# A change to a kernel

A Trainium2 kernel in raw Bass. Each change is traced through the code before it is run; then its result is given, and at the end why.

## The inputs

From the reference program:

~~~python
kernel_name = 'mk_vit_tower_cls_d2_tok_img1024_r4_85823e'
~~~

The reference program's inputs, by name, type and shape:

~~~text
x: float32 [8, 256, 64, 2]
cls_tok: float32 [1, 1, 256]
L0_tok_log_dt: float32 [256]
L0_tok_inv_A_real: float32 [256, 64]
L0_tok_A_imag: float32 [256, 64]
L0_tok_B_ri: float32 [256, 64, 2]
L0_attn_W_qkv: float32 [256, 768]
L0_attn_b_qkv: float32 [768]
L0_attn_W_proj: float32 [256, 256]
L0_attn_b_proj: float32 [256]
L0_ffn_Wr: float32 [256, 8]
L0_ffn_W1: float32 [8, 256, 384]
L0_ffn_W2: float32 [8, 384, 256]
L0_ffn_W3: float32 [8, 256, 384]
L1_attn_in_proj_w: float32 [768, 256]
L1_attn_in_proj_b: float32 [768]
L1_attn_out_proj_w: float32 [256, 256]
L1_attn_out_proj_b: float32 [256]
L1_attn_Qp_w: float32 [64, 256]
L1_attn_Qp_b: float32 [64]
L1_attn_Kp_w: float32 [64, 256]
L1_attn_Kp_b: float32 [64]
L1_attn_Vp_w: float32 [256, 256]
L1_attn_Vp_b: float32 [256]
L1_attn_lam: float32 []
L1_attn_ff1_w: float32 [1024, 256]
L1_attn_ff1_b: float32 [1024]
L1_attn_ff2_w: float32 [256, 1024]
L1_attn_ff2_b: float32 [256]
L1_attn_ln1_g: float32 [256]
L1_attn_ln1_b: float32 [256]
L1_attn_ln2_g: float32 [256]
L1_attn_ln2_b: float32 [256]
L1_ffn_w_gate: float32 [704, 256]
L1_ffn_w_up: float32 [704, 256]
L1_ffn_w_down: float32 [256, 704]
~~~

## The kernel

This version passes the check below. Parts that the changes do not touch are left out, as marked.

~~~python
import math
from contextlib import ExitStack
import concourse.bass as bass
from concourse import mybir
ALU = mybir.AluOpType
ACT = mybir.ActivationFunctionType
AX = mybir.AxisListType
F32 = mybir.dt.float32
I32 = mybir.dt.int32
ds = bass.ds
P = 128
BATCH = 8
HID = 256
SEQ = 256
NST = 64
TOK = HID + 1
KC = SEQ // P
TILES = BATCH * 2 + 1
CLS = TILES - 1
LN_EPS = 1e-5
class Steps:
    def __init__(self, eng, sem, per_unit=0):
        self.eng, self.sem, self.per = eng, sem, per_unit
        self.base, self.before, self.n = 0, 0, 0
    def begin(self):
        self.before, self.n = self.base + self.n, 0
    def unit(self, u):
        self.base, self.n = self.before + u * self.per, 0
    def end(self):
        assert self.n == self.per, (self.sem, self.n, self.per)
    def after(self, units):
        self.base, self.n = self.before + units * self.per, 0
    def __call__(self, ins):
        ins.then_inc(self.sem, 1)
        self.n += 1
        return self.base + self.n
    def wait(self):
        self.eng.wait_ge(self.sem, self.base + self.n)
# ... lines 39 to 49 left out
def bc(ap, axis, count):
    ap = ap.unsqueeze(axis)
    shape = list(ap.shape)
    shape[axis] = count
    return ap.broadcast_to(shape)
# ... lines 55 to 57 left out
def accurate_exp(nc, s, x, n, p):
    ts, stt = nc.vector.tensor_scalar, nc.vector.scalar_tensor_tensor
# ... lines 60 to 63 left out
    s(ts(p, n, ROUND_BIASED, None, ALU.subtract))
    s.wait()
    s(stt(x, p, -LN2_HIGH, x, ALU.mult, ALU.add))
    s.wait()
    s(stt(x, p, -LN2_LOW, x, ALU.mult, ALU.add))
# ... lines 69 to 72 left out
    for k in range(6, 0, -1):
        s(stt(p, p, 1.0 / math.factorial(k), x, ALU.add, ALU.mult))
        s.wait()
    s(stt(x, p, 1.0, n, ALU.add, ALU.mult))
    s.wait()
def tokenizer(nc, mem, io, loads, sem, sb, pb):
# ... lines 79 to 84 stand in the diff
    zero = sb("tk_zero", [P, SEQ])
    C = sb("tk_c", [P, 2, BATCH, P])
    B2 = sb("tk_b", [P, 2, P])
    E = sb("tk_e", [P, 3, 2, P])
    frequency = sb("tk_f", [P, P])
# ... lines 90 to 120 stand in the diff
                sp.dma_start(dst, src).then_inc(fetched, 16)
            sp.wait_ge(pst, 2)
            sp.dma_start(x_rows.rearrange("(t p) l -> p t l", p=P), bc(zero[:, :], 1, NT)).then_inc(emptied, 16)
            sp.wait_ge(cls_in, 16)
            sp.wait_ge(fetched, 16 * len(loads))
# ... lines 126 to 160 stand in the diff
            pool.wait_ge(eye, 1)
# ... lines 162 to 218 stand in the diff
            block_im(0, 0, True)
            block_im(1, 1, True)
            with pool.Fori(1, BLOCKS // 2) as i:
                for p in range(2):
                    block_im(2 * i + p, p, False)
        @block.vector
# ... lines 225 to 232 stand in the diff
            s(stt(zi, frequency[:, :], 0.5, dt, ALU.mult, ALU.mult))
            s.wait()
            s(tt(zi2, zi, zi, ALU.mult))
            s(ts(u, zr, -1.0, 1.0, ALU.mult, ALU.add))
            s(ts(v, zr, 1.0, None, ALU.add))
            s.wait()
            s(tt(den, u, u, ALU.mult))
            s(tt(num, u, v, ALU.mult))
            s.wait()
            s(tt(den, den, zi2, ALU.add))
            s(tt(num, num, zi2, ALU.subtract))
            s.wait()
# ... lines 245 to 305 stand in the diff
            block_re(1, 1, True)
            with dve.Fori(1, BLOCKS // 2) as i:
                for p in range(2):
                    block_re(2 * i + p, p, False)
            for g in range(0, 8, 2):
                dve.wait_ge(t_ps, g + 1)
                for q in range(2):
                    nc.vector.tensor_copy(
                        h[:, q:2 * BATCH:2, :].rearrange("p c (a b) -> p c a b", b=NB)[:, :, :, 4 * g:4 * g + 4],
# ... lines 315 to 335 stand in the diff
            products(0, 0, True)
            products(1, 1, True)
# ... lines 338 to 363 stand in the diff
    if isinstance(t, int):
        src, m, r = h[:, t, :], mv[:, t, 0:1], rstd[:, t:t + 1]
    else:
        src, m, r = h[:, ds(t, 1), :], mv[:, ds(t, 1), 0], rstd[:, ds(t, 1)]
    return nc.vector.tensor_scalar(out, src, m, r, ALU.subtract, ALU.mult)
def logit(c):
    return math.log(c / (1 - c))
def band_steps(nc, s, S, T):
    ts = nc.vector.tensor_scalar
    s(ts(T[0], S, logit(0.1), 0.2, ALU.is_ge, ALU.mult))
    s(ts(T[1], S, logit(0.25), 0.7, ALU.is_ge, ALU.mult))
    s(ts(T[2], S, logit(0.85), 0.5, ALU.is_gt, ALU.mult))
    s(ts(T[3], S, logit(0.95), 0.5, ALU.is_gt, ALU.mult))
    s.wait()
def banded_scores(nc, s, S, T):
    tt, stt = nc.vector.tensor_tensor, nc.vector.scalar_tensor_tensor
    s(stt(T[0], T[0], 0.1, T[1], ALU.add, ALU.add))
    s(tt(T[2], T[2], T[3], ALU.add))
    s.wait()
    s(tt(T[0], T[0], T[2], ALU.add))
    s.wait()
    s(tt(S, S, T[0], ALU.mult))
    s.wait()
def banded_attention(nc, mem, w, loads, sem, sb, pb):
    h, ident = mem["h"], mem["ident"]
# ... lines 389 to 398 left out
    S = sb("ba_s", [P, 2, 2, TOK])
    T = sb("ba_t", [P, 4, 2, TOK])
# ... lines 401 to 407 left out
    hb = sb("ba_hb", [P, 2, 2, SEQ])
    qm = sb("ba_qm", [P, KC, BATCH, BATCH])
    ptc = sb("ba_ptc", [P, 3, BATCH])
    oTc = sb("ba_oTc", [P, KC, BATCH])
    ps = pb("ba_ps", [P, 8, 512])
# ... lines 413 to 423 stand in the diff
            for dst, src in loads:
                sp.dma_start(dst, src).then_inc(z["fetched"], 16)
            sp.wait_ge(z["fetched"], 16 * len(loads))
        @block.gpsimd
# ... lines 428 to 435 stand in the diff
                    pool.wait_ge(z["k_ps"], u - 1)
                nc.gpsimd.tensor_copy(xT[:, p, :, 0:1], xTc[:, :, ds(u, 1)]).then_inc(z["xc_ready"], 1)
            def with_bias(u, p):
                if not isinstance(u, int):
                    pool.wait_ge(z["h_done"], u - 1)
                nc.gpsimd.tensor_tensor(hb[:, p], h[:, ds(2 * u, 2), :], bc(w["bp"][:, :], 1, 2), ALU.add
                                        ).then_inc(z["hb_ready"], 1)
# ... lines 443 to 448 stand in the diff
                    with_bias(2 * i + p, p)
            pool.wait_ge(z["qk_sb"], 4 * BATCH)
            s(nc.gpsimd.tensor_tensor(qm[:, :, :, :], bc(qc[:, :, :], 3, BATCH),
                                      bc(mem["eye8"][:, :, :], 1, KC), ALU.mult))
# ... lines 453 to 455 left out
        def _(act):
            act.wait_ge(z["xct_ps"], 1)
            nc.scalar.activation(xTc[:, :, :], ps[:, YB, 0:KC * BATCH].rearrange("p (k b) -> p k b", k=KC),
                                 ACT.Copy).then_inc(z["xct_sb"], 1)
            def queries(u, p):
                act.wait_ge(z["x_ps"], u + 1)
                nc.scalar.activation(xT[:, p, :, 1:TOK], ps[:, XB, :].rearrange("p (k t) -> p k t", k=KC),
                                     ACT.Copy).then_inc(z["xt_ready"], 1)
                act.wait_ge(z["q_ps"], u + 1)
                for m in range(KC):
                    nc.scalar.activation(qT[:, p, m, :], ps[:, QB + m, 0:TOK], ACT.Identity,
                                         bias=w["bqk"][:, m:m + 1]).then_inc(z["qk_sb"], 1)
                    nc.scalar.activation(qc[:, m, ds(u, 1)], ps[:, QB + m, 0:1], ACT.Identity,
                                         bias=w["bqk"][:, m:m + 1])
            def keys(u):
                act.wait_ge(z["k_ps"], u + 1)
# ... lines 472 to 474 left out
            def probs(u):
                act.wait_ge(z["pt_ps"], u + 1)
                nc.scalar.activation(pt[:, :, :], ps[:, KB, :].rearrange("p (c q) -> p c q", c=2), ACT.Copy
                                     ).then_inc(z["pt_sb"], 1)
            def turned_out(u):
                act.wait_ge(z["ot_ps"], u + 1)
                nc.scalar.activation(oT[:, :, :], ps[:, KB + 1, :].rearrange("p (m q) -> p m q", m=KC),
                                     ACT.Copy).then_inc(z["ot_sb"], 1)
            def body(u, p, first, more):
                act.wait_ge(z["s_ps"], u + 1)
                nc.scalar.activation(S[:, p], ps[:, QB:QB + 2, 0:TOK], ACT.Copy, scale=SCALE
# ... lines 486 to 504 left out
            nc.scalar.activation(S[0:BATCH, 0, 0, :], ps[0:BATCH, QB, 0:TOK], ACT.Copy, scale=SCALE
# ... lines 506 to 510 left out
            nc.scalar.activation(ptc[:, 0:2, :], ps[:, KB, 0:2 * BATCH].rearrange("p (c b) -> p c b", c=2),
                                 ACT.Copy).then_inc(z["ptc_sb"], 1)
            nc.scalar.activation(ptc[0:1, 2, :], ps[0:1, KB, 2 * BATCH:3 * BATCH], ACT.Copy
                                 ).then_inc(z["ptc_sb"], 1)
            act.wait_ge(z["oc_ps"], 1)
            nc.scalar.activation(oTc[:, :, :], ps[:, VB, 0:KC * BATCH].rearrange("p (m b) -> p m b", m=KC),
                                 ACT.Copy).then_inc(z["oc_sb"], 1)
        @block.vector
# ... lines 519 to 525 stand in the diff
                    dve.wait_ge(z["x_ps"], u)
                normalise(nc, mem, 2 * u, xn[:, 0, :])
                normalise(nc, mem, 2 * u + 1, xn[:, 1, :]).then_inc(z["xn_ready"], 1)
            def values(u):
                dve.wait_ge(z["v_ps"], u + 1)
                tt(v[:, ds(u, 1), :, :] if not isinstance(u, int) else v[:, u],
                   ps[:, VB, :].rearrange("p (c d) -> p c d", c=2), bc(w["bv"][:, :], 1, 2), ALU.add
                   ).then_inc(z["v_sb"], 1)
                tt(vc[:, ds(u, 1), :], ps[:, CB, 0:SEQ], w["bv"][:, :], ALU.add).then_inc(z["v_sb"], 1)
            def output(u, p):
# ... lines 536 to 538 left out
                for t in range(2):
                    s(stt(on[:, t, :], vc[:, ds(u, 1), :], E[:, p, t, 0:1], ps[:, VB, t * SEQ:(t + 1) * SEQ],
# ... lines 541 to 546 left out
            def add(u, p):
                dve.wait_ge(z["y_ps"], u + 1)
                dve.wait_ge(z["hb_ready"], u + 1)
                s(tt(h[:, ds(2 * u, 2), :], hb[:, p], ps[:, YB, :].rearrange("p (t d) -> p t d", t=2), ALU.add))
                s.wait()
                dve.sem_inc(z["h_done"], 1)
                dve.sem_inc(z["y_free"], 1)
                for t in range(2):
                    s(nc.vector.bn_stats(mem["bn"][:, ds(2 * u + t, 1), :], h[:, ds(2 * u + t, 1), :]))
                s.wait()
            BAND, FINISH = 8, 8
            def body(u, p, first, more):
# ... lines 559 to 562 left out
                band_steps(nc, s, S[:, p], [T[:, j] for j in range(4)])
                if not first:
                    output(u - 1, 1 - p)
                banded_scores(nc, s, S[:, p], [T[:, j] for j in range(4)])
                nc.vector.tensor_reduce(nm[:, p, :], S[:, p], AX.X, ALU.max, negate=True
                                        ).then_inc(z["max_ready"], 1)
                if more:
                    values(u + 1)
                if not first:
                    add(u - 1, 1 - p)
# ... lines 573 to 579 stand in the diff
            output(BATCH - 1, 1)
            add(BATCH - 1, 1)
            dve.wait_ge(z["sc_sb"], 1)
            Sc = S[0:BATCH, 0, 0, :]
            for part in (band_steps, banded_scores):
                part(nc, s, Sc, [T[0:BATCH, j, 0, :] for j in range(4)])
# ... lines 586 to 593 left out
            s(tt(h[0:BATCH, CLS, :], h[0:BATCH, CLS, :], w["bp"][0:BATCH, :], ALU.add))
            s.wait()
            dve.wait_ge(z["yc_ps"], 1)
            s(tt(h[0:BATCH, CLS, :], h[0:BATCH, CLS, :], ps[0:BATCH, YB, 0:SEQ], ALU.add))
            s.wait()
            s(nc.vector.bn_stats(mem["bn"][:, CLS, :], h[:, CLS, :]))
            s.wait()
            aggregate(nc, mem)
        @block.tensor
        def _(pe):
            pe.wait_ge(z["xn_ready"], 1)
            for k in range(KC):
                last = nc.tensor.transpose(ps[:, YB, k * BATCH:(k + 1) * BATCH], xnc[0:BATCH, k * P:(k + 1) * P],
                                           ident[0:BATCH, 0:BATCH])
            last.then_inc(z["xct_ps"], 1)
            def turn(u):
                pe.wait_ge(z["xn_ready"], u + 2)
                for k in range(KC):
                    for t in range(2):
                        last = nc.tensor.transpose(ps[:, XB, k * 2 * P + t * P:k * 2 * P + (t + 1) * P],
                                                   xn[:, t, k * P:(k + 1) * P], ident[:, :])
# ... lines 615 to 667 left out
            def body(u, p, first, more):
# ... lines 669 to 690 left out
                if more:
                    features(u + 1, 1 - p, 3).then_inc(z["k_ps"], 1)
# ... lines 693 to 696 left out
            features(0, 0, 3).then_inc(z["k_ps"], 1)
# ... lines 698 to 709 left out
            for c in range(3):
                n, lo = (P, 1 + c * P) if c < 2 else (1, 0)
# ... lines 712 to 724 left out
            pe.wait_ge(z["oc_sb"], 1)
# ... lines 726 to 728 left out
            last.then_inc(z["yc_ps"], 1)
# ... lines 730 to 741 left out
XBUFS = 4
def routed_experts(nc, mem, w, d, loads, sem, sb, pb):
    h, ident = mem["h"], mem["ident"]
# ... lines 745 to 757 left out
    before = sb("ex_before", [P, P])
# ... lines 759 to 781 left out
    ps = pb("ex_ps", [P, 8, 512])
    LB, RB = 2, 3
    XB, GB, UB, TB, YB = 0, 2, 4, 6, 7
# ... lines 785 to 788 left out
    z = {n: sem("ex_" + n) for n in names}
    x_in = [sem("ex_x_in%d" % b) for b in range(XBUFS)]
    y_out = [sem("ex_y_out%d" % b) for b in range(3)]
    got_in = [sem("ex_got%d" % t) for t in range(TILES)]
    def rows_of(t):
        return BATCH if t == CLS else P
    with nc.Block() as block:
        @block.sync
        def _(sp):
            for dst, src in loads:
                sp.dma_start(dst, src).then_inc(z["fetched"], 16)
            sp.wait_ge(z["scattered"], 16 * 2 * TILES)
            def load(t):
                if t >= XBUFS:
                    sp.wait_ge(z["xt_ps"], t - XBUFS + 1)
                sp.dma_start(xin[:, t % XBUFS, :], x_rows[t * P:(t + 1) * P, :]).then_inc(x_in[t % XBUFS], 16)
# ... lines 805 to 811 left out
            sp.wait_ge(z["fetched"], 16 * len(loads))
        @block.gpsimd
        def _(pool):
            clear_spent(pool, mem)
            s = Steps(pool, z["pst"])
            reciprocal_deviation(nc, pool, mem, s)
            pool.sem_inc(z["norm_ready"], 1)
# ... lines 819 to 846 left out
        def _(act):
            cp = nc.scalar.activation
            for u in range(BATCH + 1):
# ... lines 850 to 853 left out
                cp(xs[:, u % 2, :, 0:cols], ps[:, XB + u % 2, :].rearrange("p (k t) -> p k t", k=KC)[:, :, 0:cols],
                   ACT.Copy).then_inc(z["xs_ready"], 1)
            act.wait_ge(z["d_ready"], 1)
            cp(wt[:, :, :], wt[:, :, :], ACT.Exp).then_inc(z["ex_ready"], 1)
# ... lines 858 to 863 left out
            def result(t):
# ... lines 865 to 867 left out
                cp(y[:, t % 3, :], ps[:, YB, 0:SEQ], ACT.Copy).then_inc(z["y_ready"], 1)
            turned(0)
            for t in range(NT):
                act.wait_ge(z["g_ps"], t + 1)
                if t >= 2:
                    act.wait_ge(z["hid_ready"], t - 1)
                cp(sl[:, t % 2, :], ps[:, GB + t % 2, 0:HD], ACT.Silu).then_inc(z["sl_ready"], 1)
# ... lines 875 to 880 left out
        def _(dve):
            tt, ts, stt = nc.vector.tensor_tensor, nc.vector.tensor_scalar, nc.vector.scalar_tensor_tensor
            s = Steps(dve, z["vst"])
            s(nc.vector.memset(lg[:, :, NE:NE + 6], LOW))
            s(nc.vector.memset(rep[:, :, 2:8], LOW))
            dve.wait_ge(z["norm_ready"], 1)
# ... lines 887 to 889 left out
            normalise(nc, mem, CLS, xn[:, CLS, :]).then_inc(z["xn_ready"], 1)
# ... lines 891 to 984 left out
        def _(pe):
            mm = nc.tensor.matmul
            def turn(u):
# ... lines 988 to 990 left out
                rows, tiles = (BATCH, 1) if u == BATCH else (P, 2)
# ... lines 992 to 1018 left out
            def turn_rows(t):
                pe.wait_ge(x_in[t % XBUFS], 16 * (t // XBUFS + 1))
# ... lines 1021 to 1026 left out
            def up(t, m, e):
                bank, done = ((GB, "g_ps"), (UB, "u_ps"))[m]
# ... lines 1029 to 1031 left out
                last.then_inc(z[done], 1)
# ... lines 1033 to 1065 left out
def fused_attention(nc, mem, w, loads, sem, sb, pb):
    ident, zt = mem["ident"], mem["z"]
    NH, DH, R, KEEP, FILL = 16, 16, 64, 51, 5
# ... lines 1069 to 1124 left out
    ps = pb("fa_ps", [P, 8, 512])
# ... lines 1126 to 1131 left out
    z = {n: sem("fa_" + n) for n in names}
    def image(t, u):
        return t[:, u] if isinstance(u, int) else t[:, ds(u, 1)]
    def f_before(u, s, first=False, more=True):
# ... lines 1136 to 1152 left out
    with nc.Block() as block:
        @block.sync
        def _(sp):
            for dst, src in loads:
                sp.dma_start(dst, src).then_inc(z["fetched"], 16)
            sp.wait_ge(z["fetched"], 16 * len(loads))
        @block.gpsimd
        def _(pool):
            clear_spent(pool, mem)
            s = Steps(pool, z["pst"])
# ... lines 1163 to 1167 left out
            pool.sem_inc(z["norm_ready"], 1)
# ... lines 1169 to 1180 left out
            pool.sem_inc(z["w_ready"], 1)
# ... lines 1182 to 1228 left out
            pool.wait_ge(z["xct_sb"], 1)
# ... lines 1230 to 1256 left out
        def _(act):
            cp = nc.scalar.activation
            act.wait_ge(z["norm_ready"], 1)
            cp(sg[:, 1:2], w["lam"][:, :], ACT.Exp, scale=-1.0).then_inc(z["ast"], 1)
            act.wait_ge(z["xct_ps"], 1)
            cp(xTc[:, :, :], ps[:, CB, 0:KC * BATCH].rearrange("p (k b) -> p k b", k=KC), ACT.Copy
               ).then_inc(z["xct_sb"], 1)
            act.wait_ge(z["w_ready"], 1)
# ... lines 1265 to 1291 left out
            def convert_keys(u, p, c):
                act.wait_ge(z["km_ready"], 4 * u + c + 1)
                cp(khl[0][:, p, c, 0:TOK], km[:, c % 2, :], ACT.Copy).then_inc(z["kh_done"], 1)
# ... lines 1295 to 1348 left out
            cp(pt2c[0:1, 2, :], ps[0:1, PB + 1, 2 * BATCH:3 * BATCH], ACT.Copy).then_inc(z["ptc_sb"], 1)
# ... lines 1350 to 1352 left out
            cp(ptc[0:1, 2, :], ps[0:1, PB, 2 * P:3 * P], ACT.Copy).then_inc(z["ptc_sb"], 1)
        @block.vector
        def _(dve):
            tt, ts, stt = nc.vector.tensor_tensor, nc.vector.tensor_scalar, nc.vector.scalar_tensor_tensor
            s = Steps(dve, z["vst"], 0)
# ... lines 1358 to 1369 left out
            dve.wait_ge(z["norm_ready"], 1)
            normalise(nc, mem, CLS, xnc[:, :]).then_inc(z["xn_ready"], 1)
# ... lines 1372 to 1511 left out
            dve.wait_ge(z["w_ready"], 1)
# ... lines 1513 to 1558 left out
            dve.wait_ge(z["yc_ps"], 1)
# ... lines 1560 to 1566 left out
        def _(pe):
# ... lines 1568 to 1572 left out
            last.then_inc(z["xct_ps"], 1)
            def front_step(u, name, before):
# ... lines 1575 to 1582 left out
                elif name[0] in "qkQK":
                    if name == "q0":
                        pe.wait_ge(z["xc_ready"], u + 1)
                        pe.wait_ge(z["w_ready"], 1)
# ... lines 1587 to 1600 left out
            def scores(u, sl, p, first):
# ... lines 1602 to 1610 left out
                for t in range(2):
# ... lines 1612 to 1615 left out
                    else:
                        c, j = divmod(sl - 1, 4)
                        rows = slice(32 * j, 32 * j + 2 * DH)
# ... lines 1619 to 1718 left out
            for n_done, (j, rows, src, bank, name, probs, width, out) in enumerate((
# ... lines 1720 to 1722 left out
                for c in range(3):
                    n, lo = (P, 1 + c * P) if c < 2 else (1, 0)
# ... lines 1725 to 1742 left out
            last.then_inc(z["yc_ps"], 1)
def feed_forward(nc, mem, w, weights, own, loads, sem, sb, pb):
    h, zt, ident, mv, bn = mem["h"], mem["z"], mem["ident"], mem["mv"], mem["bn"]
# ... lines 1746 to 1757 left out
    PARTS = TILES - 3
    NB = raw.shape[1] // PARTS
    wt, wm = (sb("ff_w" + n, [P, NB, BLK]) for n in "tm")
    wsc, wiv = (sb("ff_w" + n, [P, NB]) for n in ("sc", "iv"))
    ps = pb("ff_ps", [P, 8, 512])
    XB, HB, YB = 0, 2, 6
    names = ("norm_ready", "x_ready", "x_ps", "xt_ready", "xb_ready", "hid_ps", "hid_ready", "y_ps", "ag_ready",
             "dev_ready", "hb_ready", "h_done", "vst", "pst", "y_read", "fetched", "own_in", "f1_in", "f2_in", "w_scaled", "w_rounded", "dve_go", "pool_go")
    z = {n: sem("ff_" + n) for n in names}
# ... lines 1767 to 1774 left out
    with nc.Block() as block:
        @block.sync
        def _(sp):
# ... lines 1778 to 1781 left out
            for dst, src in loads:
                sp.dma_start(dst, src).then_inc(z["fetched"], 16)
            if loads:
                sp.wait_ge(z["fetched"], 16 * len(loads))
        @block.gpsimd
        def _(pool):
            clear_spent(pool, mem)
            s = Steps(pool, z["pst"])
            reciprocal_deviation(nc, pool, mem, s)
            pool.sem_inc(z["norm_ready"], 1)
            pool.wait_ge(z["own_in"], 16 * len(own))
            s.begin()
            def body(u, p):
# ... lines 1795 to 1798 left out
                else:
                    pool.wait_ge(z["h_done"], u - 1)
                nc.gpsimd.tensor_tensor(xb[:, p, :], x[:, p, :], w["c2"][:, :], ALU.add).then_inc(z["xb_ready"], 1)
                nc.gpsimd.tensor_tensor(hb[:, p, :], tile_of(h, u), w["b2"][:, :], ALU.add
                                        ).then_inc(z["hb_ready"], 1)
# ... lines 1804 to 1811 left out
                s(nc.gpsimd.tensor_tensor(dev[:, p:p + 1], dev[:, p:p + 1], mem["mhalf"][:, 0:1], ALU.pow))
# ... lines 1813 to 1843 left out
        def _(dve):
            s = Steps(dve, z["vst"])
            tt, ts = nc.vector.tensor_tensor, nc.vector.tensor_scalar
            def rows(u, p):
                s(ts(x[:, p, :], tile_of(zt, u), *((mv[:, u, 0:1], mem["rstd"][:, u:u + 1]) if isinstance(u, int)
                     else (mv[:, ds(u, 1), 0], mem["rstd"][:, ds(u, 1)])), ALU.subtract, ALU.mult))
# ... lines 1850 to 1855 left out
            def finish(u, p):
                dve.wait_ge(z["dev_ready"], u + 1)
                dve.wait_ge(z["hb_ready"], u + 1)
# ... lines 1859 to 1864 left out
                dve.sem_inc(z["h_done"], 1)
# ... lines 1866 to 1878 left out
            def body(u, p, first, more):
# ... lines 1880 to 1887 left out
                if has_part(u):
                    dve.wait_ge(z["fetched"], 16 * len(loads))
# ... lines 1890 to 1896 left out
            dve.wait_ge(z["norm_ready"], 1)
# ... lines 1898 to 1949 left out
    ts, tt = nc.vector.tensor_scalar, nc.vector.tensor_tensor
# ... lines 1951 to 1972 left out
def quantised_ffn(nc, mem, w, out, sem, sb, pb):
    h, ident = mem["h"], mem["ident"]
# ... lines 1975 to 1996 left out
    ps = pb("qf_ps", [P, 8, 512])
    XB, GB, TB, YB = 0, 1, 5, 7
# ... lines 1999 to 2001 left out
    z = {n: sem("qf_" + n) for n in names}
    def tiles(eng, body):
# ... lines 2004 to 2016 left out
        bank = ps[:, j % 8, :]
# ... lines 2018 to 2026 left out
    with nc.Block() as block:
        @block.sync
        def _(sp):
            with sp.Fori(0, BATCH) as b:
                sp.wait_ge(z["h_done"], 2 * b + 2)
                sp.dma_start(out[ds(b, 1), 1:TOK, :].rearrange("b (c p) l -> p (b c) l", p=P),
                             h[:, ds(2 * b, 2), :]).then_inc(z["stored"], 16)
            sp.wait_ge(z["h_done"], TILES)
            sp.dma_start(out[:, 0, :], h[0:BATCH, CLS, :]).then_inc(z["stored"], 16)
            sp.wait_ge(z["stored"], 16 * (BATCH + 1))
        @block.gpsimd
        def _(pool):
            clear_spent(pool, mem)
            s = Steps(pool, z["pst"])
            reciprocal_deviation(nc, pool, mem, s)
            pool.sem_inc(z["norm_ready"], 1)
            def rows(u, p):
# ... lines 2044 to 2061 left out
        def _(act):
            cp = nc.scalar.activation
# ... lines 2064 to 2069 left out
            def rows(u):
# ... lines 2071 to 2075 left out
            def hidden(u):
# ... lines 2077 to 2081 left out
                cp(hT[0:64, 5, :], ps[0:64, TB + 1, P:2 * P], ACT.Copy).then_inc(z["ht_ready"], 1)
# ... lines 2083 to 2097 left out
        def _(dve):
            tt, ts = nc.vector.tensor_tensor, nc.vector.tensor_scalar
            s = Steps(dve, z["vst"])
# ... lines 2101 to 2106 left out
            def rows(u, p):
# ... lines 2108 to 2111 left out
            def add(u):
# ... lines 2113 to 2116 left out
                dve.sem_inc(z["h_done"], 1)
# ... lines 2118 to 2136 left out
            dve.wait_ge(z["norm_ready"], 1)
# ... lines 2138 to 2144 left out
        def _(pe):
# ... lines 2146 to 2182 left out
            def project(u):
                pe.wait_ge(z["ht_ready"], u + 1)
                if not isinstance(u, int) or u:
                    pe.wait_ge(z["h_done"], u)
# ... lines 2187 to 2213 left out
def vision_tower(nc, d, out):
    with ExitStack() as top:
        stages = []
        def stage(build, *args):
            ctx, mine = ExitStack(), []
            def sem(name):
                mine.append(ctx.enter_context(nc.semaphore(name)))
                return mine[-1]
            mem["spent"] = stages[-1][0] if stages else []
            with ExitStack() as space:
                build(nc, mem, *args, sem, *allocators(space))
# ... lines 2225 to 2231 left out
        mem = {"h": keep("h", [P, TILES, SEQ]), "ident": keep("ident", [P, P]),
               "mv": keep("mv", [P, TILES, 2]), "bn": keep("bn", [P, TILES, 6]),
               "rstd": keep("rstd", [P, TILES]), "mhalf": keep("mhalf", [P, TILES]),
               "eye8": keep("eye8", [P, BATCH, BATCH])}
# ... lines 2236 to 2293 left out
def layouts(inputs):
# ... lines 2295 to 2304 left out
    def row_tiles(v):
        tiles = -(-v.shape[0] // P)
# ... lines 2307 to 2330 left out
def kernel(**inputs):
# ... lines 2332 to 2335 left out
    for name, v in layouts(inputs).items():
        shape = v.shape if v.ndim else (1,)
# ... lines 2338 to 2345 left out
~~~

## The check

Each version is built for the chip and then run in the instruction-level simulator with its race detector on. The run must end, and the outputs must be finite and agree with the reference within bounds. A version can fail by a data race, a semaphore race, a deadlock, NaN or inf, wrong values, a read of memory that it has not written, or a refusal by the build. The simulator fills memory that was never written with NaN and refuses most reads of bytes that still belong to an earlier tile. The race detector takes semaphore waits and drains, with what follows from them, as order. Queue order serves between TensorE's matmuls and transposes, except in the row-tile case below; on another engine it does not order a compute instruction's write after an earlier compute instruction's read, whatever the distance. It also counts as data races, when nothing orders them, two engines on one PSUM bank and 32-partition quadrant, reads included; two matmuls from different row tiles of one tiling mode into one bank and quadrant; and two Pool instructions in which different Q7 cores both read or both write the same 16 partitions, the cores being counted from each operand's start partition. A wait on an engine's compute instruction covers its earlier compute instructions. Most reads of SBUF or PSUM bytes last written under another tensor's name are refused, padding included.

## Change 1, to the kernel above

~~~diff
--- before.py
+++ after.py
@@ -79,6 +79,8 @@
     NB = 32
     NA = SEQ // NB
     HB = 16
+    HV = 5
+    HH = P // 2
     BLOCKS = P // HB
     x_ri, b_ri, inva, aimag, logdt, cls_tok, ident_in, x_rows = io
     h, ident = mem["h"], mem["ident"]
@@ -90,31 +92,41 @@
     decay, dt = E[:, 0, 0, :], E[:, 0, 1, :]
     V = sb("tk_v", [P, 12, P])
     G = sb("tk_g", [P, 2, BATCH, P])
-    Q = sb("tk_q", [P, 2, P, NB + 1])
+    Q = sb("tk_q", [P, 2, P, NB])
     PA = sb("tk_p", [P, 2, P, NA])
-    TR = sb("tk_tr", [P, 2, P * NB // 2])
-    TI = sb("tk_ti", [P, 2, P * NB // 2])
+    W16 = sb("tk_w", [P, 2, P])
+    TR = sb("tk_tr", [P, 2, BATCH * P])
+    TI = sb("tk_ti", [P, 2, BATCH * P])
     U = sb("tk_u", [P, 2, 2, HB, BATCH * NA])
     QB = sb("tk_qb", [P, 2, 2, HB, NB])
     KT = sb("tk_k", [P, NB, P])
     ps = pb("tk_ps", [P, 8, 512])
-    (loaded, vst, pst, w_ready, re_done, im_done, powers_v, powers_g, u_re, u_im, q_block,
-     k_ps, k_sb, t_ps, t_sb, stat, begun, cls_in, fetched, eye, emptied) = (sem("tk_" + n) for n in (
-        "loaded", "vst", "pst", "w_ready", "re_done", "im_done", "powers_v", "powers_g", "u_re",
-        "u_im", "q_block", "k_ps", "k_sb", "t_ps", "t_sb", "stat", "begun", "cls_in", "fetched", "eye", "emptied"))
-    levels = [(m, min(m, NB - m)) for m in (1, 2, 4, 8, 16)]
-    plevels = [(m, min(m, NA - 1 - m)) for m in (1, 2, 4)]
+    W = ps[:, 0, 0:2 * P].rearrange("p (q h) -> p q h", q=2)
+    BP = ps[:, 0, 2 * P:4 * P].rearrange("p (q h) -> p q h", q=2)
+    TP = ps[:, 2:4, :].rearrange("p a n -> p (a n)")
+    GP = ps[:, 4:8, :].rearrange("p a (c h) -> p (a c) h", h=P).rearrange("p (q c) h -> p q c h", q=2)
+    (loaded, x_in, vst, pst, chain, g_re, g_im, g_sb, g_ps, w16, powers16, powers_v, powers_p, powers_a, u_re, u_im,
+     u_act, q_block, k_ps, k_sb, t_ps, t_sb, begun, cls_in, fetched, eye, emptied) = (sem("tk_" + n) for n in (
+        "loaded", "x_in", "vst", "pst", "chain", "g_re", "g_im", "g_sb", "g_ps", "w16", "powers16", "powers_v",
+        "powers_p", "powers_a", "u_re", "u_im", "u_act", "q_block", "k_ps", "k_sb", "t_ps", "t_sb", "begun", "cls_in",
+        "fetched", "eye", "emptied"))
+    def grid(t, j):
+        return t[:, 0:t.shape[1] // j * j].rearrange("p (h j) -> p h j", j=j)
+    def block_out(p, r, lo, n):
+        return U[:, p, r, lo:lo + n].rearrange("p h (c a) -> p h c a", c=BATCH)[:, :, :, 1:NA]
+    def temporary(t, n):
+        return t[:, 0:n * BATCH * (NA - 1)].rearrange("p (h c a) -> p h c a", h=n, c=BATCH)
     with nc.Block() as block:
         @block.sync
         def _(sp):
             sp.dma_start(decay, inva).then_inc(loaded, 16)
-            sp.dma_start(frequency[:, :], aimag).then_inc(loaded, 16)
             for q in range(2):
                 sp.dma_start(E[q * NST:(q + 1) * NST, 0, 1, :],
                              logdt[q * P:(q + 1) * P].partition_broadcast(NST)).then_inc(loaded, 16)
-            sp.dma_start(B2[:, :, :], b_ri.rearrange("r p h -> p r h")).then_inc(loaded, 16)
-            sp.dma_start(C[:, :, :, :], x_ri.rearrange("r p c h -> p r c h")).then_inc(loaded, 16)
-            sp.dma_start(ident[:, :], ident_in).then_inc(loaded, 16)
+            sp.dma_start(frequency[:, :], aimag).then_inc(loaded, 16)
+            sp.dma_start(B2[:, :, :], b_ri.rearrange("r p h -> p r h")).then_inc(x_in, 16)
+            sp.dma_start(C[:, :, :, :], x_ri.rearrange("r p c h -> p r c h")).then_inc(x_in, 16)
+            sp.dma_start(ident[:, :], ident_in).then_inc(x_in, 16)
             sp.wait_ge(pst, 1)
             sp.dma_start(h[0:BATCH, CLS, :], cls_tok[0, 0, :].partition_broadcast(BATCH)).then_inc(cls_in, 16)
             for dst, src in loads:
@@ -126,35 +138,45 @@
             sp.wait_ge(emptied, 16)
         @block.scalar
         def _(act):
-            act.wait_ge(powers_v, 1)
-            act.wait_ge(powers_g, 1)
-            def block_powers(k, p, first):
-                if not first:
-                    act.wait_ge(k_ps, k - 1)
-                nc.scalar.activation(QB[:, p, :, :, :], Q[:, :, ds(k * HB, HB), 0:NB], ACT.Copy).then_inc(q_block, 1)
+            cp = nc.scalar.activation
+            act.wait_ge(g_im, 1)
+            cp(GP[:, 1], G[:, 1], ACT.Copy).then_inc(g_ps, 1)
+            act.wait_ge(g_re, 1)
+            cp(G[:, 0], GP[:, 0], ACT.Copy).then_inc(g_sb, 1)
+            act.wait_ge(g_sb, 1)
+            def first_step(k, p):
+                cp(U[:, p].rearrange("p r h (c a) -> p r h c a", c=BATCH)[:, :, :, :, 0],
+                   G[:, :, :, ds(k * HB, HB)].rearrange("p q c h -> p q h c"), ACT.Copy).then_inc(u_act, 1)
+            def block_powers(k, p):
+                cp(QB[:, p, :, :, :], Q[:, :, ds(k * HB, HB), :], ACT.Copy).then_inc(q_block, 1)
             def take(k, p):
                 act.wait_ge(k_ps, k + 1)
-                nc.scalar.activation(KT[:, :, ds(k * HB, HB)].rearrange("p b h -> p h b"),
-                                     ps[:, p, :].rearrange("p (h b) -> p h b", b=NB), ACT.Copy).then_inc(k_sb, 1)
-            block_powers(0, 0, True)
-            block_powers(1, 1, True)
+                cp(KT[:, :, ds(k * HB, HB)].rearrange("p b h -> p h b"),
+                   ps[:, p, :].rearrange("p (h b) -> p h b", b=NB), ACT.Copy).then_inc(k_sb, 1)
+            first_step(0, 0)
+            first_step(1, 1)
+            act.wait_ge(powers_v, 1)
+            act.wait_ge(powers_p, 1)
+            block_powers(0, 0)
+            block_powers(1, 1)
             with act.Fori(0, BLOCKS // 2 - 1) as i:
                 for p in range(2):
                     take(2 * i + p, p)
-                    block_powers(2 * i + p + 2, p, False)
+                    block_powers(2 * i + p + 2, p)
+                    first_step(2 * i + p + 2, p)
             for p in range(2):
                 take(BLOCKS - 2 + p, p)
             for g in range(1, 8, 2):
                 act.wait_ge(t_ps, g + 1)
                 for q in range(2):
-                    nc.scalar.activation(
-                        h[:, q:2 * BATCH:2, :].rearrange("p c (a b) -> p c a b", b=NB)[:, :, :, 4 * g:4 * g + 4],
-                        ps[:, g, :].rearrange("p (b q c a) -> p q c a b", b=4, q=2, c=BATCH)[:, q], ACT.Copy
-                    ).then_inc(t_sb, 1)
+                    cp(h[:, q:2 * BATCH:2, :].rearrange("p c (a b) -> p c a b", b=NB)[:, :, :, 4 * g:4 * g + 4],
+                       ps[:, g, :].rearrange("p (b q c a) -> p q c a b", b=4, q=2, c=BATCH)[:, q], ACT.Copy
+                       ).then_inc(t_sb, 1)
         @block.gpsimd
         def _(pool):
             clear_spent(pool, mem)
             s = Steps(pool, pst)
+            tt, ts = nc.gpsimd.tensor_tensor, nc.gpsimd.tensor_scalar
             s(nc.gpsimd.memset(h[:, CLS, :], 0.0))
             s(nc.gpsimd.memset(zero[:, :], 0.0))
             nc.gpsimd.memset(mem["eye8"][:, :, :], 0.0).then_inc(eye, 1)
@@ -162,57 +184,67 @@
             nc.gpsimd.affine_select(out=mem["eye8"][:, :, :], in_=mem["eye8"][:, :, :], compare_op=ALU.not_equal,
                                     fill=1.0, base=0, pattern=[[1, BATCH], [-1, BATCH]], channel_multiplier=0
                                     ).then_inc(eye, 1)
-            pool.wait_ge(loaded, 7 * 16)
-            pool.wait_ge(w_ready, 1)
+            pool.wait_ge(chain, 1)
+            pool.wait_ge(x_in, 3 * 16)
             cr, ci = C[:, 0], C[:, 1]
             br, bi = bc(B2[:, 0], 1, BATCH), bc(B2[:, 1], 1, BATCH)
-            ti = [TI[:, j, 0:BATCH * P].rearrange("p (c h) -> p c h", c=BATCH) for j in range(2)]
-            s(nc.gpsimd.tensor_tensor(ti[0], cr, bi, ALU.mult))
-            s(nc.gpsimd.tensor_tensor(ti[1], ci, br, ALU.mult))
-            s.wait()
-            s(nc.gpsimd.tensor_tensor(ti[0], ti[0], ti[1], ALU.add))
-            s.wait()
-            s(nc.gpsimd.tensor_scalar(G[:, 1], ti[0], -1.0, None, ALU.mult))
-            s.wait()
-            n = 0
-            def grow(T, m, j):
-                nonlocal n
-                pool.wait_ge(re_done, n + 1)
-                tr = T[:, 0, :, 1:j + 1]
-                tim = T[:, 1, :, 1:j + 1]
-                wr, wi = (T[:, q, :, m:m + 1].broadcast_to([P, P, j]) for q in range(2))
-                a, b = (TI[:, q, 0:P * j].rearrange("p (h j) -> p h j", j=j) for q in range(2))
-                s(nc.gpsimd.tensor_tensor(a, tr, wi, ALU.mult))
-                s(nc.gpsimd.tensor_tensor(b, tim, wr, ALU.mult))
-                s.wait()
-                s(nc.gpsimd.tensor_tensor(T[:, 1, :, m + 1:m + 1 + j], a, b, ALU.add))
-                n += 1
-                s.wait()
-                pool.sem_inc(im_done, 1)
-            for m, j in levels:
-                grow(Q, m, j)
-            n += 1
-            for m, j in plevels:
-                grow(PA, m, j)
-            pool.wait_ge(re_done, n + 1)
-            s.wait()
-            pool.sem_inc(powers_g, 1)
-            pool.wait_ge(powers_v, 1)
+            ti = [TI[:, j, :].rearrange("p (c h) -> p c h", c=BATCH) for j in range(2)]
+            s(tt(ti[0], cr, bi, ALU.mult))
+            s(tt(ti[1], ci, br, ALU.mult))
+            s.wait()
+            s(tt(ti[0], ti[0], ti[1], ALU.add))
+            s.wait()
+            s(ts(G[:, 1], ti[0], -2.0, None, ALU.mult))
+            s.wait()
+            pool.sem_inc(g_im, 1)
+            pool.wait_ge(w16, 1)
+            a, b = TI[:, 0, 0:P], TI[:, 1, 0:P]
+            s(tt(a, W16[:, 0], W16[:, 0], ALU.mult))
+            s(tt(b, W16[:, 1], W16[:, 1], ALU.mult))
+            s.wait()
+            s(tt(PA[:, 0, :, 1], a, b, ALU.subtract))
+            s.wait()
+            s(tt(a, W16[:, 0], W16[:, 1], ALU.mult))
+            s.wait()
+            s(ts(PA[:, 1, :, 1], a, 2.0, None, ALU.mult))
+            s.wait()
+            for m, j in ((1, 1), (2, 2), (4, 3)):
+                tr, tim, wr, wi = PA[:, 0, :, 1:j + 1], PA[:, 1, :, 1:j + 1], *(
+                    PA[:, q, :, m:m + 1].broadcast_to([P, P, j]) for q in range(2))
+                a, b = (grid(TI[:, q, 0:P * j], j) for q in range(2))
+                for q, (u, v, op) in enumerate(((wr, wi, ALU.subtract), (wi, wr, ALU.add))):
+                    s(tt(a, tr, u, ALU.mult))
+                    s(tt(b, tim, v, ALU.mult))
+                    s.wait()
+                    s(tt(PA[:, q, :, m + 1:m + 1 + j], a, b, op))
+                    s.wait()
+            pool.sem_inc(powers_a, 1)
+            pool.wait_ge(powers16, 1)
+            j = NB // 2 - 1
+            tr, tim, wr, wi = Q[:, 0, 0:HH, 1:j + 1], Q[:, 1, 0:HH, 1:j + 1], *(
+                Q[:, q, 0:HH, NB // 2:NB // 2 + 1].broadcast_to([P, HH, j]) for q in range(2))
+            a, b = (grid(TI[:, q, 0:HH * j], j) for q in range(2))
+            s(tt(a, tr, wi, ALU.mult))
+            s(tt(b, tim, wr, ALU.mult))
+            s.wait()
+            s(tt(Q[:, 1, 0:HH, NB // 2 + 1:NB], a, b, ALU.add))
+            s.wait()
+            pool.sem_inc(powers_p, 1)
+            pool.wait_ge(g_sb, 1)
             s.begin()
             s.per = 3
             def block_im(k, p, first):
                 s.unit(k)
                 if not first:
                     pool.wait_ge(k_ps, k - 1)
-                gr, gi = (bc(G[:, q, :, ds(k * HB, HB)].rearrange("p c h -> p h c"), 3, NA) for q in range(2))
-                pr, pi = (bc(PA[:, q, ds(k * HB, HB), :], 2, BATCH) for q in range(2))
-                a, b = (TI[:, q, 0:HB * BATCH * NA].rearrange("p (h c a) -> p h c a", h=HB, c=BATCH)
-                        for q in range(2))
-                s(nc.gpsimd.tensor_tensor(a, gi, pr, ALU.mult))
-                s(nc.gpsimd.tensor_tensor(b, gr, pi, ALU.mult))
-                s.wait()
-                s(nc.gpsimd.tensor_tensor(U[:, p, 1].rearrange("p h (c a) -> p h c a", c=BATCH), a, b,
-                                          ALU.subtract))
+                n = HB - HV
+                g = G[:, :, :, ds(k * HB + HV, n)].rearrange("p q c h -> p q h c")
+                pa = PA[:, :, ds(k * HB + HV, n), 1:NA]
+                a, b = (temporary(TI[:, q], n) for q in range(2))
+                s(tt(a, bc(g[:, 1], 3, NA - 1), bc(pa[:, 0], 2, BATCH), ALU.mult))
+                s(tt(b, bc(g[:, 0], 3, NA - 1), bc(pa[:, 1], 2, BATCH), ALU.mult))
+                s.wait()
+                s(tt(block_out(p, 1, HV, n), a, b, ALU.subtract))
                 s.wait()
                 pool.sem_inc(u_im, 1)
                 s.end()
@@ -225,8 +257,7 @@
         def _(dve):
             s = Steps(dve, vst)
             tt, ts, stt = nc.vector.tensor_tensor, nc.vector.tensor_scalar, nc.vector.scalar_tensor_tensor
-            dve.wait_ge(loaded, 7 * 16)
-            ts(B2[:, :, :], B2[:, :, :], 2.0, None, ALU.mult).then_inc(w_ready, 1)
+            dve.wait_ge(loaded, 4 * 16)
             accurate_exp(nc, s, *(E[:, j, :, :] for j in range(3)))
             zr, zi, zr2, zi2, u, v, den, num, rden = (V[:, j, :] for j in range(1, 10))
             s(stt(zr, decay, -0.5, dt, ALU.mult, ALU.mult))
@@ -245,61 +276,70 @@
             s(nc.vector.reciprocal(rden, den))
             s(nc.vector.memset(Q[:, 0, :, 0:1], 1.0))
             s(nc.vector.memset(Q[:, 1, :, 0:1], 0.0))
-            s(nc.vector.memset(PA[:, 0, :, 0:1], 1.0))
-            s(nc.vector.memset(PA[:, 1, :, 0:1], 0.0))
             s.wait()
             s(tt(Q[:, 0, :, 1], num, rden, ALU.mult))
             s(stt(Q[:, 1, :, 1], zi, 2.0, rden, ALU.mult, ALU.mult))
-            dve.wait_ge(w_ready, 1)
-            tr = [TR[:, j, 0:BATCH * P].rearrange("p (c h) -> p c h", c=BATCH) for j in range(2)]
-            s(tt(tr[0], C[:, 0], bc(B2[:, 0], 1, BATCH), ALU.mult))
-            s(tt(tr[1], C[:, 1], bc(B2[:, 1], 1, BATCH), ALU.mult))
-            s.wait()
-            s(tt(G[:, 0], tr[0], tr[1], ALU.subtract))
-            s.wait()
-            dve.sem_inc(re_done, 1)
-            n = 0
-            def grow(T, m, j):
-                nonlocal n
-                if n:
-                    dve.wait_ge(im_done, n)
-                tr_, ti_ = T[:, 0, :, 1:j + 1], T[:, 1, :, 1:j + 1]
-                wr, wi = (T[:, q, :, m:m + 1].broadcast_to([P, P, j]) for q in range(2))
-                a, b = (TR[:, q, 0:P * j].rearrange("p (h j) -> p h j", j=j) for q in range(2))
-                s(tt(a, tr_, wr, ALU.mult))
-                s(tt(b, ti_, wi, ALU.mult))
-                s.wait()
-                s(tt(T[:, 0, :, m + 1:m + 1 + j], a, b, ALU.subtract))
-                n += 1
-                s.wait()
-                dve.sem_inc(re_done, 1)
-            for m, j in levels:
-                grow(Q, m, j)
-            dve.wait_ge(im_done, n)
-            s(nc.vector.tensor_copy(PA[:, 0, :, 1:2], Q[:, 0, :, NB:NB + 1]))
-            s(nc.vector.tensor_copy(PA[:, 1, :, 1:2], Q[:, 1, :, NB:NB + 1]))
-            s.wait()
-            dve.sem_inc(re_done, 1)
-            for m, j in plevels:
-                grow(PA, m, j)
-            s.wait()
+            s.wait()
+            dve.sem_inc(chain, 1)
+            def grow(m, j, lo, n, parts):
+                hs = slice(lo, lo + n)
+                tr, tim = (Q[:, q, hs, 1:j + 1] for q in range(2))
+                wr, wi = (bc(W[:, q, hs], 2, j) for q in range(2))
+                for q in parts:
+                    a, b = grid(TR[:, q, 0:n * j], j), grid(TP[:, 0:n * j], j)
+                    s(tt(a, tr, wi if q else wr, ALU.mult))
+                    s(tt(b, tim, wr if q else wi, ALU.mult))
+                    s.wait()
+                    s(tt(Q[:, q, hs, m + 1:m + 1 + j], a, b, ALU.add if q else ALU.subtract))
+                    s.wait()
+            def power(m):
+                s(nc.vector.tensor_copy(W[:, :, :], Q[:, :, :, m]))
+                s.wait()
+            for m in (1, 2, 4):
+                power(m)
+                grow(m, m, 0, P, (0, 1))
+            power(8)
+            a, b = TR[:, 0, 0:P], TP[:, 0:P]
+            s(tt(a, Q[:, 0, :, 8], W[:, 0], ALU.mult))
+            s(tt(b, Q[:, 1, :, 8], W[:, 1], ALU.mult))
+            s.wait()
+            s(tt(W16[:, 0], a, b, ALU.subtract))
+            s(stt(W16[:, 1], Q[:, 0, :, 8], 2.0, W[:, 1], ALU.mult, ALU.mult))
+            s.wait()
+            dve.sem_inc(w16, 1)
+            grow(8, 8, 0, P, (0, 1))
+            dve.sem_inc(powers16, 1)
+            dve.wait_ge(x_in, 3 * 16)
+            s(ts(BP[:, :, :], B2[:, :, :], 2.0, None, ALU.mult))
+            s.wait()
+            tr = [t.rearrange("p (c h) -> p c h", c=BATCH) for t in (TR[:, 0, :], TP)]
+            s(tt(tr[0], C[:, 0], bc(BP[:, 0], 1, BATCH), ALU.mult))
+            s(tt(tr[1], C[:, 1], bc(BP[:, 1], 1, BATCH), ALU.mult))
+            s.wait()
+            s(tt(GP[:, 0], tr[0], tr[1], ALU.subtract))
+            s.wait()
+            dve.sem_inc(g_re, 1)
+            power(16)
+            for lo in (0, HH):
+                grow(16, NB // 2 - 1, lo, HH, (0, 1) if lo else (0,))
             dve.sem_inc(powers_v, 1)
-            dve.wait_ge(powers_g, 1)
+            dve.wait_ge(powers_a, 1)
+            dve.wait_ge(g_ps, 1)
             s.begin()
-            s.per = 3
+            s.per = 6
             def block_re(k, p, first):
                 s.unit(k)
                 if not first:
                     dve.wait_ge(k_ps, k - 1)
-                gr, gi = (bc(G[:, q, :, ds(k * HB, HB)].rearrange("p c h -> p h c"), 3, NA) for q in range(2))
-                pr, pi = (bc(PA[:, q, ds(k * HB, HB), :], 2, BATCH) for q in range(2))
-                a, b = (TR[:, q, 0:HB * BATCH * NA].rearrange("p (h c a) -> p h c a", h=HB, c=BATCH)
-                        for q in range(2))
-                s(tt(a, gr, pr, ALU.mult))
-                s(tt(b, gi, pi, ALU.mult))
-                s.wait()
-                s(tt(U[:, p, 0].rearrange("p h (c a) -> p h c a", c=BATCH), a, b, ALU.add))
-                s.wait()
+                for q, n, op in ((0, HB, ALU.add), (1, HV, ALU.subtract)):
+                    g = GP[:, :, :, ds(k * HB, n)].rearrange("p q c h -> p q h c")
+                    pa = PA[:, :, ds(k * HB, n), 1:NA]
+                    a, b = temporary(TR[:, q], n), temporary(TP, n)
+                    s(tt(a, bc(g[:, q], 3, NA - 1), bc(pa[:, 0], 2, BATCH), ALU.mult))
+                    s(tt(b, bc(g[:, 1 - q], 3, NA - 1), bc(pa[:, 1], 2, BATCH), ALU.mult))
+                    s.wait()
+                    s(tt(block_out(p, q, 0, n), a, b, op))
+                    s.wait()
                 dve.sem_inc(u_re, 1)
                 s.end()
             block_re(0, 0, True)
@@ -315,21 +355,20 @@
                         ps[:, g, :].rearrange("p (b q c a) -> p q c a b", b=4, q=2, c=BATCH)[:, q]
                     ).then_inc(t_sb, 1)
             dve.wait_ge(t_sb, 16)
-            dve.wait_ge(cls_in, 16)
-            statistics_loop(nc, dve, mem, stat)
         @block.tensor
         def _(pe):
             def products(k, p, first):
                 pe.wait_ge(u_re, k + 1)
                 pe.wait_ge(u_im, k + 1)
+                pe.wait_ge(u_act, k + 1)
                 if not first:
                     pe.wait_ge(k_sb, k - 1)
                 pe.wait_ge(q_block, k + 1)
                 pe.sem_inc(begun, 1)
                 for i in range(HB):
-                    for q in range(2):
-                        rows = slice(q * NST, (q + 1) * NST)
-                        for r in range(2):
+                    for r in range(2):
+                        for q in range(2):
+                            rows = slice(q * NST, (q + 1) * NST)
                             last = nc.tensor.matmul(ps[rows, p, i * NB:(i + 1) * NB], U[rows, p, r, i, :],
                                                     QB[rows, p, r, i, :], start=(r == 0), stop=(r == 1))
                 last.then_inc(k_ps, 1)
@@ -338,26 +377,23 @@
             with pe.Fori(1, BLOCKS // 2) as i:
                 for p in range(2):
                     products(2 * i + p, p, False)
-            pe.wait_ge(loaded, 7 * 16)
+            pe.wait_ge(x_in, 3 * 16)
             pe.wait_ge(k_sb, BLOCKS)
             for g in range(8):
                 for j in range(4):
                     last = nc.tensor.transpose(ps[:, g, j * P:(j + 1) * P], KT[:, 4 * g + j, :], ident[:, :])
                 last.then_inc(t_ps, 1)
-def statistics_loop(nc, dve, mem, stat):
-    with dve.Fori(0, TILES) as t:
-        nc.vector.bn_stats(mem["bn"][:, ds(t, 1), :], mem["h"][:, ds(t, 1), :]).then_inc(stat, 1)
-    dve.wait_ge(stat, TILES)
-    aggregate(nc, mem)
-def aggregate(nc, mem):
-    for t in range(TILES):
+def aggregate(nc, mem, tiles=range(TILES)):
+    for t in tiles:
         nc.vector.bn_aggr(mem["mv"][:, t, :], mem["bn"][:, t, :])
-def reciprocal_deviation(nc, pool, mem, s):
-    s(nc.gpsimd.tensor_scalar(mem["rstd"][:, :], mem["mv"][:, :, 1], LN_EPS, None, ALU.add))
+def reciprocal_deviation(nc, pool, mem, s, ranges=(slice(0, TILES),)):
+    mv, rstd, mhalf = mem["mv"], mem["rstd"], mem["mhalf"]
+    for r in ranges:
+        s(nc.gpsimd.tensor_scalar(rstd[:, r], mv[:, r, 1], LN_EPS, None, ALU.add))
+        s(nc.gpsimd.memset(mhalf[:, r], -0.5))
     s.wait()
-    s(nc.gpsimd.memset(mem["mhalf"][:, :], -0.5))
-    s.wait()
-    s(nc.gpsimd.tensor_tensor(mem["rstd"][:, :], mem["rstd"][:, :], mem["mhalf"][:, :], ALU.pow))
+    for r in ranges:
+        s(nc.gpsimd.tensor_tensor(rstd[:, r], rstd[:, r], mhalf[:, r], ALU.pow))
     s.wait()
 def normalise(nc, mem, t, out):
     h, mv, rstd = mem["h"], mem["mv"], mem["rstd"]
@@ -413,11 +449,11 @@
     XB, QB, KB, VB, CB, YB = 0, 1, 3, 5, 6, 7
     names = ("xn_ready", "x_ps", "xt_ready", "xc_ready", "q_ps", "k_ps", "qk_sb", "v_ps", "v_sb", "s_ps",
              "s_sb", "max_ready", "e_ready", "pt_ps", "pt_sb", "o_ps", "on_ready", "ot_ps", "ot_sb", "y_ps", "y_free",
-             "h_done", "hb_ready", "vst", "pst", "norm_ready", "xct_ps", "xct_sb", "fetched", "stat",
+             "h_done", "hb_ready", "vst", "pst", "xct_ps", "xct_sb", "fetched",
              "qm_ready", "sc_ps", "sc_sb", "mc_ready", "ec_ready", "pc_ready", "ptc_ps", "ptc_sb", "oc_ps",
-             "oc_sb", "yc_ps")
+             "oc_sb", "yc_ps", "stat_first", "stat_rest", "norm_first", "norm_rest")
     z = {n: sem("ba_" + n) for n in names}
-    stat = z["stat"]
+    FIRST, REST = (slice(0, 2), slice(CLS, TILES)), (slice(2, CLS),)
     with nc.Block() as block:
         @block.sync
         def _(sp):
@@ -428,8 +464,9 @@
         def _(pool):
             clear_spent(pool, mem)
             s = Steps(pool, z["pst"])
-            reciprocal_deviation(nc, pool, mem, s)
-            pool.sem_inc(z["norm_ready"], 1)
+            pool.wait_ge(z["stat_first"], 1)
+            reciprocal_deviation(nc, pool, mem, s, FIRST)
+            pool.sem_inc(z["norm_first"], 1)
             pool.wait_ge(z["xct_sb"], 1)
             def front(u, p):
                 if not isinstance(u, int):
@@ -443,6 +480,10 @@
             for u in range(2):
                 front(u, u)
                 with_bias(u, u)
+                if u == 0:
+                    pool.wait_ge(z["stat_rest"], 1)
+                    reciprocal_deviation(nc, pool, mem, s, REST)
+                    pool.sem_inc(z["norm_rest"], 1)
             with pool.Fori(1, BATCH // 2) as i:
                 for p in range(2):
                     front(2 * i + p, p)
@@ -519,7 +560,16 @@
         def _(dve):
             s = Steps(dve, z["vst"], 16)
             tt, ts, stt = nc.vector.tensor_tensor, nc.vector.tensor_scalar, nc.vector.scalar_tensor_tensor
-            dve.wait_ge(z["norm_ready"], 1)
+            def measure(tiles, done):
+                for t in tiles:
+                    s(nc.vector.bn_stats(mem["bn"][:, t, :], h[:, t, :]))
+                s.wait()
+                for t in tiles:
+                    s(nc.vector.bn_aggr(mem["mv"][:, t, :], mem["bn"][:, t, :]))
+                s.wait()
+                dve.sem_inc(done, 1)
+            measure((CLS, 0, 1), z["stat_first"])
+            dve.wait_ge(z["norm_first"], 1)
             normalise(nc, mem, CLS, xnc[:, :]).then_inc(z["xn_ready"], 1)
             def front(u):
                 if not isinstance(u, int) or u:
@@ -573,7 +623,9 @@
                 assert s.n == BAND + (0 if first else FINISH)
             dve.sem_inc(z["y_free"], 1)
             front(0)
+            measure(range(2, CLS), z["stat_rest"])
             values(0)
+            dve.wait_ge(z["norm_rest"], 1)
             s.begin()
             pipelined(dve, BATCH, body)
             s.base, s.n = s.before + (BAND + FINISH) * BATCH - FINISH, 0
~~~

### Trace

1. Hunks in order.
- Constants `HV = 5`, `HH = 64`.
- `Q` loses a column, `W16` is new, `TR`/`TI` shrink to 1024 columns. New PSUM views: `W` and `BP` in bank 0, `TP` in banks 2-3, `GP` in banks 4-7 (q=0 in banks 4-5, q=1 in banks 6-7). New semaphores.
- Sync: `loaded` has 4 DMAs, `x_in` has 3.
- ScalarE: copies `G[:,1]` to `GP[:,1]` and `GP[:,0]` to `G[:,0]`; new `first_step`; the wait in `block_powers` is dropped.
- Pool: builds `G[:,1]`, all of `PA`, part of `Q[:,1]`; `block_im` covers rows 5..15.
- DVE: powers via `W`/`TP`, with `W16`, `BP`, `GP[:,0]` in between; `block_re` has 6 steps; statistics removed.
- PE: `u_act` wait, r/q loops swapped, `x_in` wait.
- `aggregate` and `reciprocal_deviation` take ranges; attention gets `measure` and `stat_*`/`norm_*`.

2. Operand legality. Each DVE `tt` has at most one PSUM input: `W`, `TP`, `BP` or `GP` paired with an SBUF tensor, and the combine pairs `TR` with `TP`. All PSUM writes are fp32. Pool touches only `C`, `B2`, `TI`, `G`, `W16`, `PA`, `Q`, `U`, all SBUF, as the Trainium skill's "PSUM — Partial Sum Buffer" requires. `GP[:,q]` spans two banks; row 8×512 is one partition row, so dim 0 is intact. Sizes: `grow(8,8)` 128×8=1024, `grow(16,15)` 64×15=960, `temporary` 16×8×7=896, Pool 11×56=616, all within 1024.

3. DMA counts. `loaded`: decay, two `logdt`, frequency = 64 = `4 * 16`. `x_in`: 48, waited by Pool, DVE and PE. `B2` is no longer scaled in place; Pool's `-2.0` and DVE's `BP` supply the factor. Semaphores grow from 21 to 27.

4. `G`/`GP` hand-over. ScalarE writes banks 6-7 after `g_im`; DVE writes banks 4-5, then `g_re`, then ScalarE reads banks 4-5 and increments `g_sb` on completion. DVE next reads banks 4-5 in `block_re(0)` after `dve.wait_ge(powers_a, 1)` and `dve.wait_ge(g_ps, 1)`. Does anything order ScalarE's read of banks 4-5 before DVE's read of them? `g_ps` is incremented by the first copy, `cp(GP[:, 1], G[:, 1])`, which precedes the bank 4-5 read, so it does not cover it.

5. Transitive paths from `g_sb` to DVE. `g_sb` is waited by ScalarE itself and by Pool (`pool.wait_ge(g_sb, 1)`), the latter after `sem_inc(powers_a)` and `sem_inc(powers_p)`. So `powers_a` carries no knowledge of `g_sb`. `block_re(0, 0, True)` and `block_re(1, 1, True)` have `first` true and skip `k_ps`. In `block_re(0)`, q=0, the first instruction reads `g[:, 0]` = `GP[:,0]`, all 8 c rows, banks 4 and 5, 128 partitions. ScalarE's `cp(G[:, 0], GP[:, 0])` reads the same banks and quadrants. DVE's waits between `sem_inc(g_re)` and that read are its own `vst`, `powers_a` and `g_ps`, and none follows from `g_sb`. The check counts two engines on one bank and quadrant as a race, reads included, and the PSUM page cited above states read against read collides. In time the two are far apart (DVE runs `power(16)` and three `grow` parts in between), but semaphore order is what counts, and it is absent: a PSUM bank conflict.

6. Bank 0, `W`/`BP` against PE. The last DVE access is `grow(16, ...)`, closed by `s.wait()`; `products(0)` waits `u_re >= 1`, incremented later. Closed. PE writes banks 0 and 1 only in `products`. The final transposes into banks 2-7 follow `u_re >= 8` from `products(7)`, which comes after DVE's last `TP`/`GP` access and `s.wait()`. ScalarE's bank 4-7 accesses are covered by `u_act`.

7. Matmul reorder. Order is now r0q0 (start), r0q1 (start), r1q0, r1q1. q0 writes partitions 0-63, q1 64-127: different quadrants of bank p, so each start clears only its own quadrants. For each i, the start precedes its accumulate with no other start on those quadrants in between. Different row tiles stay in different quadrants.

8. `Q` sharing. DVE writes columns 2..16 of both parts, then `powers16`. Pool reads `Q[:, :, 0:64, 1:16]` and column 16, writes `Q[:,1,0:64,17:32]`. DVE writes `Q[:,0,0:64,17:32]` and both parts for h 64..127, reads columns ≤16. Elements are disjoint. ScalarE's `block_powers` waits `powers_v` and `powers_p`. On DVE, `power(m)` overwrites `W` after the `s.wait()` ending `grow`. `grow(8,8)` rewrites `TR[:,0]`/`TP` after the wait following the `W16` ops. `BP` does not overlap `W`.

9. `PA`. Pool writes column 1 from `W16` after `w16`, then 2, 3-4, 5-7; column 0 is never written and never read (`1:NA`). Each rewrite of `a`/`b` follows an `s.wait()`. DVE waits `powers_a`. Values: w^32 = (W16)², with W16 = (w^8)².

10. `U` and `QB` reuse. `first_step` writes a=0 elements, DVE writes part 0 rows 0-15 and part 1 rows 0-4, Pool part 1 rows 5-15, at a=1..7: full cover, disjoint. In the ScalarE loop, i=0, p=0: `take(0)` waits `k_ps >= 1`, then `block_powers(2,0)` and `first_step(2,0)` overwrite buffer 0, which `products(0)` has finished. Last trip i=2, p=1: `take(5)` waits 6, writes block 7. `u_act` totals 2+6=8, matching the last wait. `first_step` reads `G[:,0]` after `act.wait_ge(g_sb, 1)` and `G[:,1]` after `g_im`. At a=0 the old formulas give gr and gi, matching the copy. `s.per = 6` equals 2×3 increments; Pool keeps 3.

11. Deadlock check. `chain` → `g_im` → `g_ps`; `w16` → `powers_a`; `powers16` → `powers_p`; `g_re` → `g_sb` → Pool blocks. No cycle.

12. Attention. `measure((CLS,0,1))` reads `h` after the block boundary; sync waited `cls_in` and DVE `t_sb >= 16`. Pool waits `stat_first`, writes `rstd`/`mhalf` on 0:2 and 16:17, with waits between steps. `front(0)` uses tiles 0,1; `measure(2..15)` writes other `mv` entries; Pool's `stat_rest` wait comes after `xc_ready` for u=0, so PE's features and `values(0)` are not blocked. `norm_rest` precedes the loop. `s.begin()` takes in the 6+28 new `vst` counts. Pool waits `stat_first` only after `clear_spent`; the body of `clear_spent` is left out.

13. Weighing. Steps 6-12 close. Step 5 stands: ScalarE's read of `GP[:,0]` and DVE's first read of it in `block_re(0)` hit banks 4-5 with no semaphore chain between them, on every schedule, since the gap lies in the waits and not in timing. The build raises no obstacle in the printed lines. The expected first failure is a data race on PSUM in the tokenizer.

Verdict before the run: it fails with a data race (chance of passing: 14 in 100).

### Result

The version failed with a data race.

~~~text
PsumBankConflict: PSUM bank conflict (core 0): DVE READ(tk_ps) and the earlier Activation READ(tk_ps) both use PSUM bank 4, partitions 0-31, and nothing orders them: the earlier instruction is Activation instruction #2 and engine DVE is only synchronized with Activation instructions through #1.
Prior Instruction I-76 : ACT Activation wait:S[tk_g_re]>=1 out=[dt.float32@tk_g_set:[[2048, 128], [1, 1024]]] in=[dt.float32@tk_ps_set+2048:[[4096, 128], [1, 1024]], 0, 1, 0] func=ActivationFunctionType.Copy  update:S[tk_g_sb]++1
Current Instruction I-470 : DVE TensorTensor wait:S[tk_g_ps]>=1 out=[dt.float32@tk_tr_set:[[2048, 128], [1, 896]]] in=[dt.float32@tk_ps_set+2048:[[4096, 128], [1, 16], [128, 8], [0, 7]], dt.float32@tk_p_set+1:[[2048, 128], [8, 16], [0, 8], [1, 7]]] op=AluOpType.mult  update:S[tk_vst]++1
~~~

## Trying a fix

Step 5 of the trace already found this fault. DVE instruction I-470 waits `tk_g_ps` for Activation instruction #1, but it is I-76, instruction #2, that reads bank 4 and updates `tk_g_sb`. DVE needs a wait for `g_sb` before `block_re(0, 0, True)`.

~~~diff
--- before.py
+++ after.py
@@ -326,4 +326,5 @@
             dve.wait_ge(powers_a, 1)
             dve.wait_ge(g_ps, 1)
+            dve.wait_ge(g_sb, 1)
             s.begin()
             s.per = 6
~~~

The new wait orders both ScalarE copies before DVE first reads banks 4 and 5. `g_sb` reaches 1 from `g_re`, which DVE has already incremented by then, so no cycle of waits arises, and no count or space changes. Later DVE reads of `GP` meet no further ScalarE access to those banks before the transposes. The remaining risk is a second fault hidden behind this one, in the tokenizer's shared buffers or in the new attention statistics. Chance of passing: 85 in 100.

The patched version passed the check.

The run confirms that the missing wait was the only fault the check finds, though the patched version was not run on a chip. The patch cures the fault: DVE now waits for the completion of ScalarE's second copy. This makes the kept `dve.wait_ge(g_ps, 1)` redundant, since `g_sb` follows it on the same engine. Only an overlap with that copy is given up, and the printed code shows no other place to mend.

## Why change 1 failed

The rule, from the check and the Trainium skill's "PSUM — Partial Sum Buffer": two engines on one bank and 32-partition quadrant must be ordered, reads included. Before the change `block_re` read `G` in SBUF, where reads by two engines need no order.

On a chip, that page states that overlapping reads raise `PSUM_COLLISION` and mostly return wrong data. DVE runs `power(16)` and three `grow` parts between `g_re` and I-470, so an overlap looks unlikely; not run on a chip.

The trace in hindsight. The forecast before the first run was right. Steps 4 and 5 decided it, and both hold.

One sentence of step 6 is false: PE writes banks 0 and 1 not only in `products`, since the final transposes into `ps[:, g, ...]` also take `g` 0 and 1. This is harmless, because `pe.wait_ge(k_sb, BLOCKS)` puts them after ScalarE's last reads of those banks in `take`.

Step 2's "Pool touches only" is too narrow as well: Pool's memsets also write `h`, `zero` and `mem["eye8"]`. None of these is in PSUM, so its conclusion stands.

Step 12 rested partly on left-out lines: the body of `clear_spent`, which it flagged, and PE's features before `values(0)`, which it did not. The patched version differs from the failing one by one wait, and it passed, so the check finds no fault in those places or in what steps 6 to 11 closed.

To carry over. When a change moves a shared operand into PSUM, list every engine that touches each bank, reads included, and check that the waits, directly or through other engines, order the other engine's last earlier access to the same bank and quadrant before this one. A semaphore raised only by an instruction before that access does not. Test the first trips separately, where a `first` flag skips the loop's wait.
